# A change to a kernel

A Trainium2 kernel in raw Bass. Each change is traced through the code before it is run; then its result is given, and at the end why.

## The inputs

From the reference program:

~~~python
kernel_name = 'mk_lm_tower_d1_tok_ids1024_r4_21d450'
~~~

The reference program's inputs, by name, type and shape:

~~~text
x: int32 [32, 256]
L0_tok_codebook: float32 [2048, 256]
L0_tok_W1: float32 [256, 1024]
L0_tok_b1: float32 [1024]
L0_tok_W2: float32 [1024, 256]
L0_tok_b2: float32 [256]
L0_attn_q_w: float32 [1024, 256]
L0_attn_k_w: float32 [256, 256]
L0_attn_v_w: float32 [256, 256]
L0_attn_o_w: float32 [256, 1024]
L0_attn_dw_r: float32 [256, 1, 7]
L0_attn_pw_r: float32 [256, 256]
L0_attn_dw_i: float32 [256, 1, 7]
L0_attn_pw_i: float32 [256, 256]
L0_attn_gate_w: float32 [256, 256]
L0_attn_alpha_raw: float32 [1]
L0_ffn_gate_weight: float32 [64, 256]
L0_ffn_e_bias: float32 [64]
L0_ffn_w1: float32 [64, 128, 256]
L0_ffn_w2: float32 [64, 256, 128]
L0_ffn_w3: float32 [64, 128, 256]
L0_ffn_shared_gate: float32 [256, 256]
L0_ffn_shared_up: float32 [256, 256]
L0_ffn_shared_down: float32 [256, 256]
~~~

## The kernel

This version passes the check below. Parts that the changes do not touch are left out, as marked.

~~~python
from contextlib import ExitStack
import numpy as np
import concourse.bass as bass
from concourse import mybir
F32 = mybir.dt.float32
F32R = mybir.dt.float32r
F16 = mybir.dt.float16
I32 = mybir.dt.int32
ALU = mybir.AluOpType
ACT = mybir.ActivationFunctionType
AX = mybir.AxisListType.X
P = 128
B, N, D = 32, 256, 256
T = B * N
TILES = T // P
DH = D // P
# ... lines 17 to 22 left out
TAPS = 7
# ... lines 24 to 26 left out
NH, NKV, HD = 16, 4, 64
GROUPS = TILES // 8
E, TOPK, NG, TG, FF, CAP = 64, 8, 8, 4, 128, 256
# ... lines 30 to 35 left out
CREDIT = 2
# ... lines 37 to 40 left out
class Chain:
    def __init__(self, eng, sem):
        self.eng, self.sem, self.n = eng, sem, 0
    def mark(self, ins):
        ins.then_inc(self.sem, 1)
        self.n += 1
        return self.n
    def reach(self, n):
        self.eng.wait_ge(self.sem, n)
    def link(self, ins):
        self.reach(self.mark(ins))
    def restart(self):
        self.reach(self.n)
        self.eng.sem_clear(self.sem)
# ... lines 55 to 91 left out
    before = (np.arange(NG)[None, :] < np.arange(NG)[:, None]).astype(float)
# ... lines 93 to 102 left out
def build(nc, d, out, sizes):
    ctx = ExitStack()
    with ctx:
        def sb(name, shape, dt=F32):
            return ctx.enter_context(nc.sbuf_tensor(name, shape, dt))
        def sem(name):
            return ctx.enter_context(nc.semaphore(name))
        k = Kept()
        k.dve_chain, k.act_chain, k.pool_chain = sem("dve_chain"), sem("act_chain"), sem("pool_chain")
        k.table = nc.dram_tensor("code_table", [CODES, 2 * D], F32)
        k.token_rows = nc.dram_tensor("token_rows", [T, XW], F32)
        k.z = sb("z", [P, TILES * D])
        k.const = sb("const", [P, sizes["c_f32"]])
        k.idft_high = sb("idft_high", [4 * HIGH, 2, 2, P])
        k.c16 = sb("c16", [P, sizes["c_f16"]], F16)
# ... lines 118 to 129 left out
        k.idx = sb("idx", [P, TILES], I32)
        k.alpha_raw = sb("alpha_raw", [P, 1])
# ... lines 132 to 145 stand in the diff
    def __init__(self, nc, tag):
        self.nc, self.tag, self.ctx = nc, tag, ExitStack()
    def __enter__(self):
        return self
    def __exit__(self, *a):
        return self.ctx.__exit__(*a)
    def sb(self, name, shape, dt=F32):
        return self.ctx.enter_context(self.nc.sbuf_tensor(f"{self.tag}_{name}", shape, dt))
    def bank(self, name, dt=F32):
        return self.ctx.enter_context(self.nc.psum_tensor(f"{self.tag}_ps_{name}", [P, 512], dt))
    def banks(self, name, n):
        return self.ctx.enter_context(self.nc.psum_tensor(f"{self.tag}_ps_{name}", [P, n, 512], F32))
    def sems(self, names):
        return [self.ctx.enter_context(self.nc.semaphore(f"{self.tag}_{n}")) for n in names.split()]
    def block(self):
        return self.ctx.enter_context(self.nc.Block())
def stage_a(nc, d, k):
    with Stage(nc, "a") as st:
        w1_loaded, w2_loaded, c_loaded = st.sems("w1_loaded w2_loaded c_loaded")
        codes_loaded = st.sems("codes0 codes1 codes2 codes3")
        row_stored = st.sems("row_stored0 row_stored1")
        stages = st.sems("up_done gelu_done down_done row_read var_ready rstd_ready row_ready")
        up_done, gelu_done, down_done, row_read, var_ready, rstd_ready, row_ready = stages
        up = [st.bank(f"up{i}") for i in range(2)]
        down = [st.bank(f"down{i}") for i in range(2)]
# ... lines 171 to 184 left out
        def _(sp):
            for s in stages:
                sp.sem_inc(s, CREDIT)
# ... lines 188 to 195 left out
            sp.dma_start(b2, d["tok_b2"].partition_broadcast(P)).then_inc(w2_loaded, 16)
            for g in range(1, 4):
                load_codes(g)
            sp.dma_start(k.const[:, :], d["c_f32"]).then_inc(c_loaded, 16)
            sp.dma_start(k.idft_high[:, :, :, :], d["c_high"].rearrange("p (a b c) -> p a b c", a=2, b=2)
                         ).then_inc(c_loaded, 16)
# ... lines 202 to 207 stand in the diff
                for r in range(4):
                    sp.wait_ge(row_ready, done(g * 4 + r))
                    sp.dma_start(k.table[bass.ds(g * 512 + r * P, P), :], rows[r % 2]).then_inc(row_stored[r % 2], 16)
# ... lines 211 to 213 left out
        def _(pe):
            def body(g):
                for h in range(HC):
                    pe.wait_ge(gelu_done, done(g * HC + (h - 2)))
                    for c in range(DH):
                        mm = nc.tensor.matmul(up[h % 2][:, :], w1[:, c, h * P:(h + 1) * P],
                                              codes_T[:, c, bass.ds(g * 512, 512)], start=c == 0, stop=c == DH - 1)
                    mm.then_inc(up_done, 1)
                for r in range(4):
                    if r == 0:
                        pe.wait_ge(gelu_done, done(g * HC + (HC - 1)))
                        pe.wait_ge(w2_loaded, 16 * 2)
                    pe.wait_ge(row_read, done(g * 4 + (r - 2)))
                    for h in range(HC):
                        mm = nc.tensor.matmul(down[r % 2][:, 0:D], hid[:, h, r * P:(r + 1) * P], w2[:, h, :],
# ... lines 229 to 238 left out
        def _(act):
            act.wait_ge(w1_loaded, 16 * 2)
            with act.Fori(0, 4) as g:
                for h in range(HC):
# ... lines 243 to 245 left out
                    nc.scalar.activation(hid[:, h, :], up[h % 2][:, :], ACT.Gelu_apprx_tanh,
                                         bias=b1[:, h:h + 1]).then_inc(gelu_done, 1)
            act.wait_ge(c_loaded, 16 * 5)
            nc.scalar.activation(k.alpha[:, 0:1], k.alpha_raw[:, :], ACT.Sigmoid)
        @block.gpsimd
        def _(pool):
            pool.wait_ge(c_loaded, 16 * 5)
            with pool.Fori(0, 8) as i:
                for par in range(2):
                    pool.wait_ge(var_ready, done(2 * i + par))
                    pool.sem_inc(k.pool_waited, 1)
                    nc.gpsimd.tensor_tensor(rstd[par], veps[par], k.cols[:, 4:5], ALU.pow).then_inc(rstd_ready, 1)
        @block.vector
        def _(dve):
            ch = Chain(dve, k.dve_chain)
            dve.wait_ge(w2_loaded, 16 * 2)
            with dve.Fori(0, 4) as g:
                for r in range(4):
# ... lines 264 to 266 left out
                    nc.vector.tensor_tensor(row[:, D:2 * D], down[r % 2][:, 0:D], b2, ALU.add).then_inc(row_read, 1)
# ... lines 268 to 273 left out
                                                    ALU.subtract, ALU.mult))
                    nc.vector.tensor_tensor(row[:, D:2 * D], row[:, 0:D], row[:, D:2 * D], ALU.add).then_inc(row_ready, 1)
# ... lines 276 to 291 stand in the diff
        conv = [st.sb(f"conv{i}", [P, DH, 2, 8, HIGH]) for i in range(2)]
        act_in = [st.sb(f"gelu{i}", [P, DH, 2, 2, 4 * HIGH]) for i in range(2)]
# ... lines 294 to 301 left out
        BATCHES, PAIRS = B, B // 2
        @block.sync
# ... lines 304 to 312 stand in the diff
                nc.gpsimd.tensor_copy(tile_idx[slot][:, :], k.idx[:, bass.ds(s * 2, 2)]).then_inc(idx_ready, 1)
                pool.wait_ge(idx_ready, s + 1)
                pool.sem_inc(k.pool_waited, 1)
                for t in range(2):
                    nc.gpsimd.indirect_dma_start(rows[slot][:, t, :], None, k.table[:, :],
                                                 bass.IndirectOffsetOnAxis(ap=tile_idx[slot][:, t:t + 1], axis=0),
                                                 bounds_check=CODES - 1).then_inc(rows_gathered[slot], 16)
            def z_add(s, c):
                pool.wait_ge(summed, done(s))
                pool.sem_inc(k.pool_waited, 1)
                nc.gpsimd.tensor_tensor(k.z[:, bass.ds(s * 2 * D, 2 * D)], k.z[:, bass.ds(s * 2 * D, 2 * D)],
                                        total[c % 4][:, :], ALU.add).then_inc(z_done, 1)
            def free_slot(s):
                pool.wait_ge(dft_done, done(s))
                pool.sem_inc(k.pool_waited, 1)
                pool.wait_ge(kept, done(s))
                pool.sem_inc(k.pool_waited, 1)
            for c in range(4):
                gather(c, c)
            for c in range(4):
                free_slot(c)
                gather(c + 4, c)
# ... lines 335 to 344 left out
        def _(pe):
            def spectrum(i, c):
                s, slot = 4 * i + c, c % 4
                pe.wait_ge(rows_gathered[slot], i * 32 + 32 * (c // 4 + 1))
                pe.wait_ge(high_copied, done(s - 1))
# ... lines 350 to 353 left out
                mm.then_inc(dft_done, 1)
            def gate_up(pair):
                pe.wait_ge(low_copied, done(2 * pair + 1))
                pe.wait_ge(gate_ready, done(pair - 1))
                for o in range(DH):
                    for c in range(DH):
                        mean = k.low_T[:, c, bass.ds(pair * 4 * LOWC, 4 * LOWC)].rearrange("p (q n) -> p q n", n=2 * LOW)[:, :, 0]
                        mm = nc.tensor.matmul(gate_ps[:, o * 8:(o + 1) * 8], gate_w[:, c, o * P:(o + 1) * P], mean,
                                              start=c == 0, stop=c == DH - 1)
                mm.then_inc(gate_mm, 1)
            def gate_turn(s, u, pair):
                pe.wait_ge(gate_ready, done(pair))
                pe.wait_ge(gate_copied, done(s - 1))
# ... lines 367 to 371 left out
                mm.then_inc(gate_turned, 1)
            def mixing(s, u, pair, pair_par):
                if u == 0:
                    pe.wait_ge(gelu_done, done(pair))
                pe.wait_ge(mixed_copied, done(s - 2))
                for r in range(2):
                    for c in range(DH):
                        mm = nc.tensor.matmul(mix_ps[0:4 * HIGH, u, r * D:(r + 1) * D], act_in[pair_par][:, c, r, u, :],
                                              pw[:, r, c, :], start=c == 0, stop=c == DH - 1)
                mm.then_inc(mixed, 1)
            def inverse(s, u):
                pe.wait_ge(mixed_copied, done(s))
                pe.wait_ge(summed, done(s - 2))
# ... lines 385 to 388 left out
                mm.then_inc(back_mm, 1)
            def body(i, j, last=PAIRS):
# ... lines 391 to 401 left out
                inverse(s, 0)
# ... lines 403 to 409 stand in the diff
            for c in range(2):
# ... lines 411 to 418 left out
        def _(act):
            def unpack(s, slot, u, pair, pair_par):
                act.wait_ge(dft_done, done(s))
                spec = spec_ps[:, :, 0:2 * SPEC].rearrange("p c (t n) -> p c t n", t=2)
                nc.scalar.activation(k.low_T[:, :, bass.ds(s * 2 * LOWC, 2 * LOWC)].rearrange("p c (t n) -> p c t n", t=2),
                                     spec[:, :, :, 0:LOWC], ACT.Copy).then_inc(low_copied, 1)
                act.wait_ge(conv_done, done(pair - 2))
# ... lines 426 to 429 left out
                ins.then_inc(high_copied, 1)
                nc.scalar.activation(k.z[:, bass.ds(s * 2 * D, 2 * D)].rearrange("p (t n) -> p t n", t=2),
                                     rows[slot][:, :, D:2 * D], ACT.Copy).then_inc(kept, 1)
            def tap0(s, pair, pair_par):
                act.wait_ge(high_copied, done(s))
                act.wait_ge(gelu_done, done(pair - 2))
# ... lines 436 to 440 left out
                last.then_inc(first_tap, 1)
            def gate_fn(pair):
                act.wait_ge(gate_mm, done(pair))
                act.wait_ge(gate_turned, done(2 * pair - 1))
                nc.scalar.activation(spread[:, :, :], gate_ps[:, 0:DH * 8].unsqueeze(2).to_broadcast([P, DH * 8, CHUNK]),
                                     ACT.Tanh, scale=0.5 / CHUNK).then_inc(gate_ready, 1)
            def gate_copy(s, slot, first=False):
                act.wait_ge(gate_turned, done(s))
                if not first:
                    act.wait_ge(summed, done(s - 4))
                nc.scalar.activation(gate[slot][:, :], turn_ps[:, :], ACT.Copy).then_inc(gate_copied, 1)
            def gelu(pair, pair_par, first=False):
                act.wait_ge(conv_done, done(pair))
                if not first:
                    act.wait_ge(mixed, done(pair * 2 - 3))
                nc.scalar.activation(act_in[pair_par][:, :, :, :, :].rearrange("p c r u n -> p (c r u n)"),
                                     conv[pair_par][:, :, :, :, :].rearrange("p c r q l -> p (c r q l)"), ACT.Gelu
                                     ).then_inc(gelu_done, 1)
            def mix_copy(s, u):
                act.wait_ge(mixed, done(s))
                act.wait_ge(back_mm, done(s - 2))
                nc.scalar.activation(mix[u][:, :, :].rearrange("p r n -> p (r n)"), mix_ps[0:4 * HIGH, u, :],
                                     ACT.Copy).then_inc(mixed_copied, 1)
            def body(i, j, last=PAIRS):
# ... lines 465 to 476 left out
                    tap0(s + 5, pair + 2, j % 2)
# ... lines 478 to 484 stand in the diff
                    unpack(2 * pair + u, 2 * pair + u, u, pair, pair)
# ... lines 486 to 497 left out
        def _(dve):
            ch = Chain(dve, k.dve_chain)
            def convolve(pair, par, marks, taps):
                if taps[0] == 1:
                    dve.wait_ge(first_tap, done(pair))
                for tap in taps:
                    for g in range(4):
# ... lines 505 to 508 left out
                        ins = nc.vector.scalar_tensor_tensor(
                            out=acc, in0=high[par][:, c, r, :, :, tap:tap + HIGH].rearrange("p u q l -> p (u q) l"),
                            scalar=dw[:, r, c, tap:tap + 1], in1=acc, op0=ALU.mult, op1=ALU.add)
                        if tap == TAPS - 1 and g == 3:
                            ins.then_inc(conv_done, 1)
                        else:
                            marks[g] = ch.mark(ins)
            def sum_up(s, slot):
                dve.wait_ge(back_mm, done(s))
                dve.wait_ge(gate_copied, done(s))
                if not (isinstance(s, int) and s < 4):
                    dve.wait_ge(z_done, done(s - 4))
                nc.vector.scalar_tensor_tensor(out=total[slot][:, :], in0=gate[slot][:, :], scalar=1.0,
                                               in1=back_ps[:, slot % 2, :], op0=ALU.add, op1=ALU.mult).then_inc(summed, 1)
# ... lines 523 to 529 left out
                    convolve(pair + 1, (j + 1) % 2, marks, (4, 5, 6))
                sum_up(s, 2 * j % 4)
# ... lines 532 to 538 stand in the diff
            ch.restart()
            rounds = PAIRS // 2 - 1
# ... lines 541 to 545 left out
                body(rounds, j, last=2 - j)
            sum_up(BATCHES - 1, 3)
# ... lines 548 to 562 stand in the diff
        v = [st.sb(f"v{i}", [P, NKV * HD]) for i in range(2)]
        prob = st.sb("prob", [P, 4, 4, P])
# ... lines 565 to 569 left out
        vals = st.sb("vals", [P, NH // 2, P])
# ... lines 571 to 573 left out
        INV = 1.0 / float(np.sqrt(HD))
        @block.sync
# ... lines 576 to 583 stand in the diff
                for par in range(2):
                    g = 2 * i + par
                    pool.wait_ge(kv_mm, done(g - 2))
                    pool.sem_inc(k.pool_waited, 1)
                    nc.gpsimd.tensor_copy(rows[par][:, :, :], k.low_T[:, :, bass.ds(g * P, P)]).then_inc(rows_ready, 1)
        @block.tensor
        def _(pe):
            def q_product(g, par):
# ... lines 592 to 594 left out
                for hp in range(NH // 2):
                    for c in range(DH):
                        mm = nc.tensor.matmul(psA[:, hp // 4, hp % 4 * P:(hp % 4 + 1) * P], q_w[:, c, hp * P:(hp + 1) * P],
                                              rows[par][:, c, :], start=c == 0, stop=c == DH - 1)
                mm.then_inc(q_mm, 1)
            def kv_products(g, par):
                pe.wait_ge(out_copied, done(g - 2))
                pe.wait_ge(low_scaled, done(g - 1))
                for j in range(NKV):
                    for c in range(DH):
                        nc.tensor.matmul(psA[:, 2, j * P:(j + 1) * P], k_w[:, c, j * P:(j + 1) * P], rows[par][:, c, :],
                                         start=c == 0, stop=c == DH - 1)
                for c in range(DH):
                    nc.tensor.matmul(psA[:, 3, 0:NKV * HD], rows[par][:, c, :], v_w[:, c, :], start=c == 0, stop=c == DH - 1)
                for c in range(DH):
                    mm = nc.tensor.transpose(psA[:, 3, NKV * HD + c * P:NKV * HD + (c + 1) * P], rows[par][:, c, :], k.ident)
# ... lines 611 to 630 left out
            def values(g, par, more):
# ... lines 632 to 635 left out
                for jj in range(2):
                    for parity in range(2):
                        for half in range(2):
                            j = 2 * jj + half
                            mm = nc.tensor.matmul(psA[parity * HD:(parity + 1) * HD, jj, half * 2 * P:(half + 1) * 2 * P],
                                                  v[par][:, j * HD:(j + 1) * HD],
# ... lines 642 to 644 left out
            def out_product(g):
                pe.wait_ge(values_act, done(g))
                pe.wait_ge(values_dve, done(g))
                for hp in range(NH // 2):
                    mm = nc.tensor.matmul(psA[:, 2, 0:D], vals[:, hp, :], o_w[:, hp, :], start=hp == 0, stop=hp == NH // 2 - 1)
                mm.then_inc(out_mm, 1)
            def body(g, par, more=True):
# ... lines 652 to 655 left out
                    kv_products(g + 1, 1 - par)
                values(g, par, more)
# ... lines 658 to 664 stand in the diff
                    mm = nc.tensor.matmul(psA[:, hp // 4, hp % 4 * P:(hp % 4 + 1) * P], q_w[:, c, hp * P:(hp + 1) * P],
                                          rows[0][:, c, :], start=c == 0, stop=c == DH - 1)
# ... lines 667 to 675 left out
        def _(act):
# ... lines 677 to 680 left out
            def low_scale(g, par):
                act.wait_ge(kv_copied, done(g))
                act.wait_ge(out_copied, done(g - 2))
                nc.scalar.activation(low_rows[par][:, :], psA[:, 3, NKV * HD:], ACT.Copy, scale=k.alpha[:, 0:1]
                                     ).then_inc(low_scaled, 1)
            def exps(g):
                for n in range(4):
                    act.wait_ge(max_ready, done(g * 4 + n))
                    for i in range(4):
                        ins = nc.scalar.activation(prob[:, n, i, :], prob[:, n, i, :], ACT.Exp, scale=INV,
                                                   bias=shift[:, n, i:i + 1], accum_out=rsum[:, n, i:i + 1])
                    ins.then_inc(exp_done, 1)
            def body(g, par, more=True):
# ... lines 694 to 703 left out
                act.wait_ge(out_mm, done(g - 1))
                nc.scalar.activation(vals[:, 0:4, :].rearrange("p h n -> p (h n)"), psA[:, 0, :], ACT.Copy
                                     ).then_inc(values_act, 1)
                if more:
                    exps(g + 1)
            q_copy(0, 0)
            act.wait_ge(kv_copied, done(0))
            nc.scalar.activation(low_rows[0][:, :], psA[:, 3, NKV * HD:], ACT.Copy, scale=k.alpha[:, 0:1]
                                 ).then_inc(low_scaled, 1)
            exps(0)
# ... lines 714 to 719 left out
        def _(dve):
            ch = Chain(dve, k.dve_chain)
            def kv_copy(g, par):
                dve.wait_ge(kv_mm, done(g))
                nc.vector.tensor_copy(kT[par][:, :, :].rearrange("p j n -> p (j n)"), psA[:, 2, :])
                nc.vector.tensor_copy(v[par][:, :], psA[:, 3, 0:NKV * HD]).then_inc(kv_copied, 1)
# ... lines 726 to 741 left out
            def body(g, par, more=True):
# ... lines 743 to 754 left out
                    row_max(g + 1)
                dve.wait_ge(out_mm, done(g))
                dve.wait_ge(low_scaled, done(g))
                nc.vector.scalar_tensor_tensor(out=k.att[:, bass.ds(g * D, D)], in0=psA[:, 2, 0:D], scalar=k.alpha[:, 0:1],
                                               in1=low_rows[par][:, :], op0=ALU.mult, op1=ALU.subtract).then_inc(out_copied, 1)
            kv_copy(0, 0)
            row_max(0)
            ch.restart()
            with dve.Fori(0, GROUPS // 2 - 1) as i:
                for par in range(2):
# ... lines 765 to 769 left out
def stage_d(nc, d, k, out):
    QT = 4
    STEPS = TILES // QT
    QE = QT * E
# ... lines 774 to 780 stand in the diff
                         "counted total_ready up_mm silu_done hidden_ready down_mm out_ready rows_ready pow_done split_done weights_split weighted")
# ... lines 782 to 791 stand in the diff
        xT_hi = [st.sb(f"xT_hi{i}", [P, DH, QT * P], F32R) for i in range(2)]
# ... lines 793 to 808 left out
        sel = st.sb("sel", [P, QE], F16)
        before = st.sb("before", [P, E], F16)
# ... lines 811 to 815 left out
        route_ps, count_ps = st.bank("route"), st.bank("count")
# ... lines 817 to 819 left out
        def _(sp):
            for s in stages:
# ... lines 822 to 831 stand in the diff
                    sp.wait_ge(rows_ready, done(s))
                    sp.wait_ge(x_ready, done(s))
                    sp.dma_start(k.token_rows[bass.ds(s * QT * P, QT * P), :].rearrange("(t p) n -> p t n", p=P),
                                 x[c][:, :, :]).then_inc(rows_stored[c], 16)
                    sp.wait_ge(out_ready, done(s))
                    sp.dma_start(out[bass.ds(s * QT * P, QT * P), :].rearrange("(t p) n -> p t n", p=P),
                                 res[par][:, :, :]).then_inc(out_stored[par], 16)
            for s in rows_stored:
                sp.wait_ge(s, 16 * (ROUNDS + 1))
            for s in out_stored:
                sp.wait_ge(s, 16 * (STEPS // 2 + 1))
        @block.gpsimd
        def _(pool):
            pool.wait_ge(k.trash_zeroed, 1)
            pool.dma_start(out[T:T + CAP, :].rearrange("(t p) n -> p t n", p=P),
                           k.zeros.rearrange("p (t n) -> p t n", t=HALVES)).then_inc(k.trash_stored, 16)
            def norm_factors(s):
                pool.wait_ge(var_ready, done(s))
                pool.sem_inc(k.pool_waited, 1)
                pool.wait_ge(x_ready, done(s - 1))
                pool.sem_inc(k.pool_waited, 1)
# ... lines 853 to 857 left out
                pool.sem_inc(k.pool_waited, 1)
                nc.gpsimd.tensor_tensor(shift[:, :], neg_mean[:, :], rstd[:, :], ALU.mult).then_inc(rstd_ready, 1)
            def split_x(s, par):
                pool.wait_ge(xT_ready, done(s))
                pool.sem_inc(k.pool_waited, 1)
                pool.wait_ge(up_mm, done(2 * s - 3))
                pool.sem_inc(k.pool_waited, 1)
# ... lines 865 to 868 left out
            def weights(s, slot):
                w = x[slot][:, :, D:XW]
                pool.wait_ge(weighted, done(s))
                pool.sem_inc(k.pool_waited, 1)
# ... lines 873 to 875 left out
                nc.gpsimd.tensor_tensor(w, w, winv[:, :].unsqueeze(2).to_broadcast([P, QT, E]), ALU.mult).then_inc(rows_ready, 1)
            def totals(s):
                pool.wait_ge(chosen, done(s))
                pool.sem_inc(k.pool_waited, 1)
                pool.wait_ge(counts_mm, done(s))
                pool.sem_inc(k.pool_waited, 1)
                for t in range(QT - 1):
                    ch.link(nc.gpsimd.tensor_tensor(before[:, :], before[:, :], sel[:, t * E:(t + 1) * E], ALU.add))
                nc.gpsimd.tensor_tensor(before[:, :], before[:, :], sel[:, (QT - 1) * E:QT * E], ALU.add).then_inc(total_ready, 1)
# ... lines 885 to 888 left out
            pool.wait_ge(counts_zeroed, 2)
# ... lines 890 to 909 left out
        def _(pe):
# ... lines 911 to 943 left out
            def down_product(s, par, tiles):
                if tiles[0] == 0:
                    pe.wait_ge(hidden_ready, done(s * 2 + 1))
                for t in tiles:
                    for f in range(2):
                        mm = nc.tensor.matmul(x_ps[:, t // 2, t % 2 * D:(t % 2 + 1) * D], hidden[par][:, f, t * P:(t + 1) * P],
                                              down[:, f, :], start=f == 0, stop=f == 1)
                if tiles[-1] == QT - 1:
                    mm.then_inc(down_mm, 1)
            def count(s):
# ... lines 954 to 956 left out
                for t in range(QT):
                    to = count_ps[:, t * E:(t + 1) * E]
                    nc.tensor.matmul(to, k.ones, before[:, :], start=True, stop=False)
                    for u in range(t):
                        nc.tensor.matmul(to, k.ones, sel[:, u * E:(u + 1) * E], start=False, stop=False)
                    mm = nc.tensor.matmul(to, k.tri, sel[:, t * E:(t + 1) * E], start=False, stop=True)
                mm.then_inc(counts_mm, 1)
            def body(i, c, left=STEPS):
# ... lines 965 to 973 left out
                if left > 1:
# ... lines 975 to 988 stand in the diff
                    body(i, c)
# ... lines 990 to 992 left out
        def _(act):
            def normalise(i, c):
# ... lines 995 to 997 left out
                for t in range(QT):
                    ins = nc.scalar.activation(x[slot][:, t, 0:D], h[slot][:, t, :], ACT.Identity, scale=rstd[:, t:t + 1],
                                               bias=shift[:, t:t + 1])
                ins.then_inc(x_ready, 1)
            def turn_copy(s, par):
                act.wait_ge(turned, done(s))
                act.wait_ge(up_mm, done(2 * s - 3))
                for to in (xT[par], xT_hi[par]):
                    ins = nc.scalar.activation(to[:, :, :].rearrange("p c n -> p (c n)"),
# ... lines 1007 to 1016 left out
            def body(i, c, left=STEPS):
# ... lines 1018 to 1022 left out
                    normalise(i, c + 2)
                if left > 1:
                    score(s + 1, nxt)
                    silu_fn(s + 1, 0)
            normalise(0, 0)
            normalise(0, 1)
            act.wait_ge(turned, done(0))
            for to in (xT[0], xT_hi[0]):
                ins = nc.scalar.activation(to[:, :, :].rearrange("p c n -> p (c n)"),
# ... lines 1032 to 1041 left out
        def _(dve):
# ... lines 1043 to 1045 left out
            def token_norm(s, slot):
                dve.wait_ge(low_mm, done(s))
                dve.wait_ge(rstd_ready, done(s - 1))
                for b in range(2):
                    ch.mark(tt(h[slot][:, 2 * b:2 * b + 2, :].rearrange("p t n -> p (t n)"), low_ps[:, b, :],
                               k.z[:, bass.ds(s * QT * D + b * 2 * D, 2 * D)], ALU.add))
                ch.reach(ch.n)
                for t in range(QT):
                    ins = nc.vector.bn_stats(stats[:, t, :], h[slot][:, t, :])
                    if t == 0:
                        ins.then_inc(h_ready, 1)
                    else:
                        ch.mark(ins)
                ch.reach(ch.n)
                for t in range(QT):
                    ins = nc.vector.bn_aggr(mv[:, t, :], stats[:, t, :])
                ins.then_inc(var_ready, 1)
# ... lines 1063 to 1088 left out
            def choose(s):
                ch.reach(ch.n)
                ch.link(nc.vector.scalar_tensor_tensor(
                    out=biased[:, :].rearrange("p (g e) -> p g e", e=E // NG),
                    in0=l3[:, :].unsqueeze(2).to_broadcast([P, QT * NG, E // NG]), scalar=float(TG),
                    in1=biased[:, :].rearrange("p (g e) -> p g e", e=E // NG), op0=ALU.is_lt, op1=ALU.mult))
                for t in range(QT):
                    ch.mark(nc.vector.max(best[:, t, :], biased[:, t * E:(t + 1) * E]))
                ch.reach(ch.n)
                for t in range(QT):
                    ch.mark(nc.vector.match_replace(taken[:, t * E:(t + 1) * E], best[:, t, :],
                                                    biased[:, t * E:(t + 1) * E], NEG))
# ... lines 1101 to 1115 left out
            def result(i, c):
# ... lines 1117 to 1120 left out
                    ins = tt(res[par][:, 2 * b:2 * b + 2, :].rearrange("p t n -> p (t n)"), x_ps[:, b, :],
                             h[c][:, 2 * b:2 * b + 2, :].rearrange("p t n -> p (t n)"), ALU.add)
# ... lines 1123 to 1129 stand in the diff
            nc.vector.memset(before[:, :], 0.0).then_inc(counts_zeroed, 1)
# ... lines 1131 to 1137 stand in the diff
                    token_norm(s + 2, (c + 2) % ROUND)
                act_mul(s, par, 1)
                rank_groups(s, par)
                choose(s)
                weigh(s, c, par)
                if left > 1:
# ... lines 1144 to 1156 stand in the diff
                for c in range(ROUND):
                    body(i, c)
# ... lines 1159 to 1162 left out
def stage_e(nc, d, k, out):
    PAIRS, LEAD, AHEAD, ROUND = E // 2, 4, 3, 4
    LOOPS = (PAIRS - LEAD) // 2
    with Stage(nc, "e") as st:
        w_loaded = st.sems("w_loaded0 w_loaded1 w_loaded2 w_loaded3")
        gathered = st.sems("gathered0 gathered1 gathered2 gathered3")
        added = st.sems("added0 added1")
        stages = st.sems("indices_ready gi_ready counts_mm counts_copied bounds_ready tile_found picked compared turned xT_ready "
                         "gate_mm up_mm gate_ready hidden_ready down_mm weights_ready scaled")
        (indices_ready, gi_ready, counts_mm, counts_copied, bounds_ready, tile_found, picked, compared, turned, xT_ready,
         gate_mm, up_mm, gate_ready, hidden_ready, down_mm, weights_ready, scaled) = stages
        cts = st.sb("cts", [P, P], F16)
        bounds = st.sb("bounds", [P, 2])
        hot = st.sb("hot", [P, CAP], F16)
# ... lines 1177 to 1196 left out
        def _(sp):
            for s in stages:
                sp.sem_inc(s, CREDIT)
            def load(i, c):
                sp.dma_start(w[c][:, :], d["experts"][bass.ds(ROUND * i + c, 1), :, :].rearrange("a p n -> p (a n)")
                             ).then_inc(w_loaded[c], 16)
# ... lines 1203 to 1209 left out
        def _(pool):
            def gather(i, c):
                s, slot = ROUND * i + c, c % ROUND
                pool.wait_ge(gi_ready, done(s))
                pool.sem_inc(k.pool_waited, 1)
                if not (isinstance(s, int) and s < ROUND):
                    pool.wait_ge(turned, done(s - ROUND))
                    pool.sem_inc(k.pool_waited, 1)
# ... lines 1218 to 1221 left out
            def add(i, c):
                s, par = ROUND * i + c, c % 2
                pool.wait_ge(scaled, done(s))
                pool.sem_inc(k.pool_waited, 1)
                if not (isinstance(s, int) and s == 0):
                    pool.wait_ge(added[1 - par], 64 * i + 32 * ((c + 1) // 2))
                    pool.sem_inc(k.pool_waited, 1)
# ... lines 1229 to 1245 left out
            for s in added:
                pool.wait_ge(s, 32 * (E // 2))
        @block.tensor
        def _(pe):
# ... lines 1250 to 1277 left out
            def expand(i, c):
# ... lines 1279 to 1281 left out
                pe.wait_ge(w_loaded[slot], 16 * i + 16 * (c // ROUND + 1))
# ... lines 1283 to 1314 left out
        def _(act):
# ... lines 1316 to 1328 left out
            def gate_fn(s, par):
                act.wait_ge(gate_mm, done(s))
                act.wait_ge(hidden_ready, done(s - 2))
                nc.scalar.activation(gate[par][:, :], gate_ps[:, 0:CAP], ACT.Silu).then_inc(gate_ready, 1)
# ... lines 1333 to 1363 left out
        def _(dve):
# ... lines 1365 to 1404 left out
            def act_mul(i, c):
                s, par = ROUND * i + c, c % 2
                dve.wait_ge(gate_ready, done(s))
# ... lines 1408 to 1442 left out
def kernel(x, L0_tok_codebook, L0_tok_W1, L0_tok_b1, L0_tok_W2, L0_tok_b2, L0_attn_q_w, L0_attn_k_w, L0_attn_v_w,
# ... lines 1444 to 1454 left out
    dw = _np.stack([a_(L0_attn_dw_r)[:, 0], a_(L0_attn_dw_i)[:, 0]]).reshape(2, DH, P, TAPS).transpose(2, 0, 1, 3)
    k_T = a_(L0_attn_k_w).reshape(NKV, 1, HD, D).repeat(2, 1).reshape(NKV * 2 * HD, D).T
# ... lines 1457 to 1482 left out
~~~

## The check

Each version is built for the chip and then run in the instruction-level simulator with its race detector on. The run must end, and the outputs must be finite and agree with the reference within bounds. A version can fail by a data race, a semaphore race, a deadlock, NaN or inf, wrong values, a read of memory that it has not written, or a refusal by the build. The simulator fills memory that was never written with NaN and refuses most reads of bytes that still belong to an earlier tile.

## Change 1, to the kernel above

~~~diff
--- before.py
+++ after.py
@@ -132,14 +132,28 @@
         k.alpha = sb("alpha", [P, 1])
         k.low_T = sb("low_T", [P, DH, TILES * LOWC])
         k.att = sb("att", [P, GROUPS * D])
-        k.counts = sb("counts", [P, 1 + E * TILES], F16)
+        k.counts = sb("counts", [P, 2 + E * TILES], F16)
         k.gather_idx = sb("gather_idx", [P, E, HALVES], I32)
         k.scatter_idx = sb("scatter_idx", [P, E, HALVES], I32)
         k.zeros = sb("zeros", [P, HALVES * D])[:, :]
         k.trash_zeroed, k.trash_stored, k.pool_waited = sem("trash_zeroed"), sem("trash_stored"), sem("pool_waited")
-        stage_a(nc, d, k)
-        stage_b(nc, d, k)
-        stage_c(nc, d, k)
+        k.b_loaded, k.c_loaded, k.d_loaded = sem("b_loaded"), sem("c_loaded"), sem("d_loaded")
+        k.route = sb("route", [P, DH, E])
+        k.shared = sb("shared", [P, DH, 2 * D])
+        k.down = sb("down", [P, DH, D])
+        k.bias = sb("bias", [P, E])
+        k.o_w = k.counts[:, 0:NH * D].bitcast(F32).rearrange("p (c n) -> p c n", c=NH // 2)
+        with Stage(nc, "cw") as cw:
+            k.q_w = cw.sb("q_w", [P, DH, NH * HD])
+            k.k_w = cw.sb("k_w", [P, DH, NKV * 2 * HD])
+            k.v_w = cw.sb("v_w", [P, DH, NKV * HD])
+            with Stage(nc, "bw") as bw:
+                k.pw = bw.sb("pw", [P, 2, DH, D])
+                k.gate_w = bw.sb("gate_w", [P, DH, D])
+                k.dw = bw.sb("dw", [P, 2, DH, TAPS])
+                stage_a(nc, d, k)
+                stage_b(nc, d, k)
+            stage_c(nc, d, k)
         stage_d(nc, d, k, out)
         stage_e(nc, d, k, out)
 class Stage:
@@ -202,6 +216,9 @@
             sp.dma_start(k.c16[:, :], d["c_f16"]).then_inc(c_loaded, 16)
             sp.dma_start(k.idx[:, :], d["x"]).then_inc(c_loaded, 16)
             sp.dma_start(k.alpha_raw[:, :], d["alpha_raw"].partition_broadcast(P)).then_inc(c_loaded, 16)
+            sp.dma_start(k.pw[:, :, :, :], d["pw_T"].rearrange("r (c p) n -> p r c n", p=P)).then_inc(k.b_loaded, 16)
+            sp.dma_start(k.gate_w[:, :, :], d["gate_wT"].rearrange("(c p) n -> p c n", p=P)).then_inc(k.b_loaded, 16)
+            sp.dma_start(k.dw[:, :, :, :], d["dw"].rearrange("p (r c t) -> p r c t", r=2, c=DH)).then_inc(k.b_loaded, 16)
             for s in row_stored:
                 sp.sem_inc(s, 16)
             with sp.Fori(0, 4) as g:
@@ -276,16 +293,14 @@
                 ch.restart()
 def stage_b(nc, d, k):
     with Stage(nc, "b") as st:
-        w_loaded, pads_zeroed = st.sems("w_loaded pads_zeroed")
+        pads_zeroed = st.sems("pads_zeroed")[0]
         rows_gathered = st.sems("rows_gathered0 rows_gathered1 rows_gathered2 rows_gathered3")
         idx_ready = st.sems("idx_ready")[0]
-        stages = st.sems("dft_done gate_mm gate_turned mixed back_mm low_copied high_copied first_tap gate_ready gate_copied "
-                         "gelu_done mixed_copied conv_done summed z_done kept")
-        (dft_done, gate_mm, gate_turned, mixed, back_mm, low_copied, high_copied, first_tap, gate_ready, gate_copied,
-         gelu_done, mixed_copied, conv_done, summed, z_done, kept) = stages
-        pw = st.sb("pw", [P, 2, DH, D])
-        gate_w = st.sb("gate_w", [P, DH, D])
-        dw = st.sb("dw", [P, 2, DH, TAPS])
+        stages = st.sems("kept dft_done gate_mm gate_turned mixed back_mm low_copied high_copied first_tap gate_ready gate_copied "
+                         "gelu_done mixed_copied conv_done summed z_done")
+        (kept, dft_done, gate_mm, gate_turned, mixed, back_mm, low_copied, high_copied, first_tap, gate_ready, gate_copied,
+         gelu_done, mixed_copied, conv_done, summed, z_done) = stages
+        pw, gate_w, dw = k.pw, k.gate_w, k.dw
         rows = [st.sb(f"rows{i}", [P, 2, 2 * D]) for i in range(4)]
         tile_idx = [st.sb(f"tile_idx{i}", [P, 2], I32) for i in range(4)]
         high = [st.sb(f"high{i}", [P, DH, 2, 2, 4, PAD + HIGH]) for i in range(2)]
@@ -304,9 +319,8 @@
         def _(sp):
             for s in stages:
                 sp.sem_inc(s, CREDIT)
-            sp.dma_start(pw[:, :, :, :], d["pw_T"].rearrange("r (c p) n -> p r c n", p=P)).then_inc(w_loaded, 16)
-            sp.dma_start(gate_w[:, :, :], d["gate_wT"].rearrange("(c p) n -> p c n", p=P)).then_inc(w_loaded, 16)
-            sp.dma_start(dw[:, :, :, :], d["dw"].rearrange("p (r c t) -> p r c t", r=2, c=DH)).then_inc(w_loaded, 16)
+            for w, name in ((k.q_w, "q_T"), (k.k_w, "k_T"), (k.v_w, "v_T"), (k.o_w, "o_T")):
+                sp.dma_start(w[:, :, :], d[name].rearrange("(c p) n -> p c n", p=P)).then_inc(k.c_loaded, 16)
         @block.gpsimd
         def _(pool):
             def gather(s, slot):
@@ -403,7 +417,7 @@
                 if last > 1:
                     gate_turn(s + 3, 1, pair + 1)
                 inverse(s + 1, 1)
-            pe.wait_ge(w_loaded, 16 * 3)
+            pe.wait_ge(k.b_loaded, 16 * 3)
             for c in range(4):
                 spectrum(0, c)
             gate_up(0)
@@ -478,7 +492,7 @@
                 if last > 1:
                     gate_copy(s + 3, nxt + 1)
                     gelu(pair + 1, (j + 1) % 2)
-            act.wait_ge(w_loaded, 16 * 3)
+            act.wait_ge(k.b_loaded, 16 * 3)
             act.wait_ge(pads_zeroed, 2)
             for pair in range(2):
                 for u in range(2):
@@ -532,7 +546,7 @@
             for t in range(2):
                 nc.vector.memset(high[t][:, :, :, :, :, 0:PAD].rearrange("p c r u q l -> p (c r u q) l"), 0.0
                                  ).then_inc(pads_zeroed, 1)
-            dve.wait_ge(w_loaded, 16 * 3)
+            dve.wait_ge(k.b_loaded, 16 * 3)
             convolve(0, 0, [0] * 4, range(1, TAPS))
             for j in range(2):
                 body(0, j)
@@ -548,15 +562,11 @@
             ch.restart()
 def stage_c(nc, d, k):
     with Stage(nc, "c") as st:
-        w_loaded = st.sems("w_loaded")[0]
         stages = st.sems("rows_ready q_mm kv_mm q_copied kv_copied scores_mm biased max_ready exp_done normed turned "
                          "turned_act turned_dve values_mm values_act values_dve out_mm out_copied low_scaled")
         (rows_ready, q_mm, kv_mm, q_copied, kv_copied, scores_mm, biased, max_ready, exp_done, normed, turned,
          turned_act, turned_dve, values_mm, values_act, values_dve, out_mm, out_copied, low_scaled) = stages
-        q_w = st.sb("q_w", [P, DH, NH * HD])
-        k_w = st.sb("k_w", [P, DH, NKV * 2 * HD])
-        v_w = st.sb("v_w", [P, DH, NKV * HD])
-        o_w = st.sb("o_w", [P, NH // 2, D])
+        q_w, k_w, v_w, o_w = k.q_w, k.k_w, k.v_w, k.o_w
         rows = [st.sb(f"rows{i}", [P, DH, P]) for i in range(2)]
         qT = [st.sb(f"qT{i}", [P, NH // 2, P]) for i in range(2)]
         kT = [st.sb(f"kT{i}", [P, NKV, P]) for i in range(2)]
@@ -576,8 +586,9 @@
         def _(sp):
             for s in stages:
                 sp.sem_inc(s, CREDIT)
-            for w, name in ((q_w, "q_T"), (k_w, "k_T"), (v_w, "v_T"), (o_w, "o_T")):
-                sp.dma_start(w[:, :, :], d[name].rearrange("(c p) n -> p c n", p=P)).then_inc(w_loaded, 16)
+            for w, name in ((k.route, "route_T"), (k.shared, "shared_T"), (k.down, "down_T")):
+                sp.dma_start(w[:, :, :], d[name].rearrange("(c p) n -> p c n", p=P)).then_inc(k.d_loaded, 16)
+            sp.dma_start(k.bias[:, :], d["e_bias"].partition_broadcast(P)).then_inc(k.d_loaded, 16)
         @block.gpsimd
         def _(pool):
             with pool.Fori(0, GROUPS // 2) as i:
@@ -658,7 +669,7 @@
                 if more:
                     scores(g + 1, 1 - par)
                 out_product(g)
-            pe.wait_ge(w_loaded, 16 * 4)
+            pe.wait_ge(k.c_loaded, 16 * 4)
             pe.wait_ge(rows_ready, done(0))
             for hp in range(NH // 2):
                 for c in range(DH):
@@ -774,7 +785,7 @@
     ROUND = 4
     ROUNDS = STEPS // ROUND
     with Stage(nc, "d") as st:
-        w_loaded, counts_zeroed = st.sems("w_loaded counts_zeroed")
+        counts_zeroed = st.sems("counts_zeroed")[0]
         rows_stored = st.sems("rows_stored0 rows_stored1 rows_stored2 rows_stored3")
         out_stored = st.sems("out_stored0 out_stored1")
         stages = st.sems("low_mm h_ready var_ready rstd_ready x_ready turned xT_ready route_mm scores_ready chosen counts_mm "
@@ -782,10 +793,7 @@
         (low_mm, h_ready, var_ready, rstd_ready, x_ready, turned, xT_ready, route_mm, scores_ready, chosen, counts_mm,
          counted, total_ready, up_mm, silu_done, hidden_ready, down_mm, out_ready, rows_ready, pow_done,
          split_done, weights_split, weighted) = stages
-        route = st.sb("route", [P, DH, E])
-        shared = st.sb("shared", [P, DH, 2 * D])
-        down = st.sb("down", [P, DH, D])
-        bias = st.sb("bias", [P, E])
+        route, shared, down, bias = k.route, k.shared, k.down, k.bias
         h = [st.sb(f"h{i}", [P, QT, D]) for i in range(ROUND)]
         x = [st.sb(f"x{i}", [P, QT, XW]) for i in range(ROUND)]
         xT = [st.sb(f"xT{i}", [P, DH, QT * P]) for i in range(2)]
@@ -822,10 +830,6 @@
                 sp.sem_inc(s, CREDIT)
             for s in rows_stored + out_stored:
                 sp.sem_inc(s, 16)
-            sp.dma_start(route[:, :, :], d["route_T"].rearrange("(c p) n -> p c n", p=P)).then_inc(w_loaded, 16)
-            sp.dma_start(shared[:, :, :], d["shared_T"].rearrange("(c p) n -> p c n", p=P)).then_inc(w_loaded, 16)
-            sp.dma_start(down[:, :, :], d["down_T"].rearrange("(c p) n -> p c n", p=P)).then_inc(w_loaded, 16)
-            sp.dma_start(bias[:, :], d["e_bias"].partition_broadcast(P)).then_inc(w_loaded, 16)
             with sp.Fori(0, ROUNDS) as i:
                 for c in range(ROUND):
                     s, par = ROUND * i + c, c % 2
@@ -975,14 +979,14 @@
                     up(s + 1, nxt, 0)
                 down_product(s, par, (2, 3))
                 count(s)
-            pe.wait_ge(w_loaded, 16 * 4)
-            pe.wait_ge(counts_zeroed, 2)
-            pe.wait_ge(weights_split, 2 + CREDIT)
+            pe.wait_ge(k.d_loaded, 16 * 4)
             low_bins(0, 0)
             low_bins(0, 1)
             turn(0, 0)
             routing(0, 0)
+            pe.wait_ge(weights_split, 2 + CREDIT)
             up(0, 0, 0)
+            pe.wait_ge(counts_zeroed, 2)
             low_bins(0, 2)
             with pe.Fori(0, ROUNDS - 1) as i:
                 for c in range(ROUND):
@@ -1123,7 +1127,7 @@
                 ins.then_inc(out_ready, 1)
             def count(s):
                 dve.wait_ge(counts_mm, done(s))
-                to = k.counts[:, 1:].rearrange("p (e t) -> p t e", e=E)[:, bass.ds(s * QT, QT), :]
+                to = k.counts[:, 1:1 + E * TILES].rearrange("p (e t) -> p t e", e=E)[:, bass.ds(s * QT, QT), :]
                 nc.vector.tensor_scalar(to, count_ps[:, 0:QE].rearrange("p (t e) -> p t e", t=QT), COUNT_MAX, None, ALU.min
                                         ).then_inc(counted, 1)
             ch.link(nc.vector.memset(k.zeros, 0.0))
@@ -1131,7 +1135,7 @@
             nc.vector.memset(k.counts[:, 0:1], 0.0).then_inc(counts_zeroed, 1)
             nc.vector.memset(l3[:, :], 0.0).then_inc(k.trash_zeroed, 1)
             ch.restart()
-            dve.wait_ge(w_loaded, 16 * 4)
+            dve.wait_ge(k.d_loaded, 16 * 4)
             def body(i, c, left=STEPS):
                 s, par = ROUND * i + c, c % 2
                 if left > 2:
@@ -1144,13 +1148,13 @@
                     act_mul(s + 1, 1 - par, 0)
                 result(i, c)
                 count(s)
+            token_norm(0, 0)
+            token_norm(1, 1)
             flat = [q[:, :, :].rearrange("p c n -> p (c n)") for q in (shared, shared_hi, shared_lo)]
             nc.vector.tensor_copy(flat[1], flat[0]).then_inc(weights_split, 1)
             dve.wait_ge(weights_split, 1 + CREDIT)
             tt(flat[2], flat[0], shared_hi[:, :, :].bitcast(F32).rearrange("p c n -> p (c n)"), ALU.subtract
                ).then_inc(weights_split, 1)
-            token_norm(0, 0)
-            token_norm(1, 1)
             act_mul(0, 0, 0)
             ch.restart()
             with dve.Fori(0, ROUNDS - 1) as i:
~~~

### Trace

1. Hunks in order.
 - build: `counts` grows from 1+E*TILES to 2+E*TILES. New semaphores are `k.b_loaded`, `k.c_loaded`, `k.d_loaded`. Route, shared, down and bias become kept buffers. `k.o_w` is an F32 view of `k.counts`. `cw` (q_w, k_w, v_w) and `bw` (pw, gate_w, dw) enclose the stages.
 - stage_a sync: three loads for stage b on `k.b_loaded`.
 - stage_b: local `w_loaded` goes, `kept` moves to the head of the credit list, and weights come from `k`. Sync loads the stage c weights on `k.c_loaded`. PE, ACT and DVE wait for `k.b_loaded` 48.
 - stage_c: local weights and `w_loaded` go. Sync loads the stage d weights on `k.d_loaded`. PE waits for `k.c_loaded` 64.
 - stage_d: local weights and loads go. PE and DVE wait for `k.d_loaded` 64. PE's `weights_split` and `counts_zeroed` waits move later, `count` gets an explicit end index, and two `token_norm` calls move ahead of the weight split.

2. Shape of the alias. E*TILES = 64*64 = 4096, so `counts` has 4098 F16 elements, 8196 bytes per partition, a whole number of 4-byte words. `k.counts[:, 0:NH * D]` is 4096 F16 = 2048 F32 = [P, 8, 256]. The old `o_w` was [P, NH//2, D] = [P, 8, 256], and `o_T` arranged with p=128 gives c = 1024/128 = 8. The operand of `out_product` is `o_w[:, hp, :]`, F32 in SBUF, at a multiple of 4 bytes from the view's start. The old 8194-byte row would not have divided by 4; the added element fixes that.

3. Does anything write `counts` while it holds `o_w`? The printed writes are the memset of `k.counts[:, 0:1]` and `count`, both in stage_d. The last `o_w` read is PE's `out_product` in stage_c, whose `out_mm` is waited for by DVE before its last `out_copied`; the stage d writes are DVE's own and come later. The view closes. `1:1 + E * TILES` is 4096 elements, so the (e t) split still divides; an unadjusted `1:` would have had 4097. Stage e's reads of `counts` are left out.

4. Who writes the moved weights before use? pw, gate_w and dw: 3 loads, 48, waited for in stage_b by `pe`, `act` and `dve` with `k.b_loaded, 16 * 3`. q, k, v, o: 4 loads, 64, waited for by PE, which alone reads them. Route, shared, down, bias: 4 loads, 64, waited for by PE and DVE. Each wait is for the full total, so partial counts cannot mislead. The old names vanished, so every old wait on them is in the diff.

5. Lifetimes. `bw` is closed after stage_b and its bytes go to stage_c; `cw` after stage_c. The loads are waited for before then. No load targets bytes that an earlier stage owns, since these buffers are allocated before stage_a.

6. Space. q, k, v are 8192+4096+2048 = 14336 bytes; the stage d weights are 512+4096+2048+256 = 6912; the stage b weights are 4096+2048+112 = 6256. Stage b grows by 21248 bytes and stage a by 27504. Stage d, with its four 4 KiB `h`, four 5 KiB `x` and doubled xT, hidden and res buffers, grows only by two bytes. The sizes of `const` and `c16` are not printed, so no total can be formed; stage b's printed buffers are clearly smaller than stage d's.

7. Stage d start. PE: low_bins(0,0), low_bins(0,1), turn(0,0), routing(0,0), then the split wait. DVE: memsets, token_norm(0,0), token_norm(1,1), then the split. Can they block? token_norm(1) waits for `low_mm` of 1, which precedes turn on PE, and `rstd_ready` of 0, which Pool makes from `var_ready` of 0. ACT's normalise(0,1) needs var_ready of 1, before the split on DVE. turn needs normalise(0,0). DVE then reaches the split with no wait on routing, and `up` is released at 4 = credit 2 + two increments. Nothing in the printed order forms a cycle. `before` is first read in `count`, after `counts_zeroed, 2`. The DVE split keeps its `weights_split, 1 + CREDIT` wait between the copy and the subtraction that reads it.

8. DVE chain. `ch.restart()` precedes token_norm as before, and the next restart still follows `act_mul(0, 0, 0)`. The split adds no mark. The second token_norm waits for rstd_ready of 0, which follows the first bn_aggr, before its shared `stats` is rewritten.

9. A removed side effect: the old `w_loaded` loads were issued after all of SP's credits, so waiting for them also ordered an engine after every credit. Now `b_loaded` comes from stage a. Does each increment in stage b still follow its credit? PE waits for `high_copied` of -1, which only the credit supplies, so kept through high_copied are credited. ACT waits for `conv_done` of -2, value 1, covering first_tap, gate_ready, gate_copied, gelu_done and mixed_copied. `inverse(0)` waits for `summed` of -2, covering summed. `kept` at its old last place would have been uncovered with ACT four increments ahead; at the head it is covered by dft_done.

10. `z_done` is now the last credit. Pool's first z_add follows `summed` of 0, hence the credit of summed, but no printed wait orders it after the credit of z_done. DVE's first wait is at s=4: value 3, from credit 2 + one add, or on paper from three adds with the credit still pending. sum_up 0..3 skip the wait, so three adds can come first. Either way the first add has happened, since Pool's adds are counted in order, so the bytes of `total` are safe. SP's credit stands one instruction behind that of summed. The pairing of increments stays a possible semaphore race; lines of the Pool loop that might add order are left out.

11. Stages c and d, same question. In c, `kv_products` waits for `low_scaled` of g-1; for group 0 that is the last credit, so it covers the list if the prologue calls it (left out). In d, PE's wait for `weights_split` at 4 needs both SP's 2 and DVE's 2, and DVE's own wait at 3 needs SP's 2, so PE and DVE are then behind all credits but `weighted`. Whether DVE's `weigh` can gain three increments before Pool's first wait turns on lines that are left out; token_norm's wait on rstd_ready limits the lead.

12. Weighing. Loads, alias, lifetimes and start order close. The riskiest new access is `o_w` inside `counts`, closed by `pe.wait_ge(k.c_loaded, 16 * 4)` and by stage d's writes coming after stage c. The one open suspicion is the credit of `z_done`, a semaphore race that is possible rather than certain and harms no data. The forecast is a narrow pass, with a semaphore race as the runner-up.

Verdict before the run: it passes the check (chance of passing: 60 in 100).

### Result

The version failed with a semaphore race.

~~~text
SemaphoreRace: DVE (I-1533) waits for semaphore $146 b_z_done >= 2, which can be met by SP (I-495) (incremented it to 2) and also by Pool (I-626) (incremented it to 3), Pool (I-660) (incremented it to 4), Pool (I-696) (incremented it to 5): on hardware the wait may pass after either.
~~~

## Trying a fix

Step 10 of the trace already found this fault. SP (I-495) is the late credit of `z_done`, to 2; Pool's I-626, I-660 and I-696 are adds to 3, 4 and 5. DVE's wait, I-1533, is `done(s - 4)` at 2, so likely for s = 3. `weighted`, last in stage d, may be exposed likewise.

~~~diff
--- before.py
+++ after.py
@@ -298,7 +298,7 @@
         idx_ready = st.sems("idx_ready")[0]
         stages = st.sems("kept dft_done gate_mm gate_turned mixed back_mm low_copied high_copied first_tap gate_ready gate_copied "
-                         "gelu_done mixed_copied conv_done summed z_done")
+                         "gelu_done mixed_copied z_done conv_done summed")
         (kept, dft_done, gate_mm, gate_turned, mixed, back_mm, low_copied, high_copied, first_tap, gate_ready, gate_copied,
-         gelu_done, mixed_copied, conv_done, summed, z_done) = stages
+         gelu_done, mixed_copied, z_done, conv_done, summed) = stages
         pw, gate_w, dw = k.pw, k.gate_w, k.dw
         rows = [st.sb(f"rows{i}", [P, 2, 2 * D]) for i in range(4)]
@@ -790,8 +790,8 @@
         out_stored = st.sems("out_stored0 out_stored1")
         stages = st.sems("low_mm h_ready var_ready rstd_ready x_ready turned xT_ready route_mm scores_ready chosen counts_mm "
-                         "counted total_ready up_mm silu_done hidden_ready down_mm out_ready rows_ready pow_done split_done weights_split weighted")
+                         "counted total_ready up_mm silu_done hidden_ready down_mm out_ready rows_ready pow_done split_done weighted weights_split")
         (low_mm, h_ready, var_ready, rstd_ready, x_ready, turned, xT_ready, route_mm, scores_ready, chosen, counts_mm,
          counted, total_ready, up_mm, silu_done, hidden_ready, down_mm, out_ready, rows_ready, pow_done,
-         split_done, weights_split, weighted) = stages
+         split_done, weighted, weights_split) = stages
         route, shared, down, bias = k.route, k.shared, k.down, k.bias
         h = [st.sb(f"h{i}", [P, QT, D]) for i in range(ROUND)]
~~~

`inverse(0, 0)` waits for `summed` at 1, which only the credit can supply. With `z_done` credited before it, PE's `back_mm`, DVE's first sum and Pool's first add all follow that credit. In stage d the DVE wait for `weights_split` at 3 now covers `weighted`. Counts and space stay as they were. What remains is a fault in stages c to e that the first one hid, above all where prologue lines are left out. Chance of passing: 80 in 100.

The patched version passed the check.

The run confirms that the reordered credits remove the reported race; the patched version was not run on a chip. The patch cures the fault and gives up nothing of the change. Placing `z_done` beside `kept` at the head would serve as well. "exposed likewise" is a guess at left-out lines: step 11 left the lead of `weigh` over Pool's first wait open. The hunk for `weighted` was not run alone, so its need is not proven.

## Why change 1 failed

The rule comes from the message: a wait that unordered increments can meet in more than one way is a semaphore race, even if the data are safe. An increment that the wait did not count is safe if it is ordered after the wait or after the increments that the wait counted.

In the passing kernel SP issued the `w_loaded` loads after all credits, and DVE waited for 48 before its first sum. That put every add of Pool behind every credit, wherever a semaphore stood in the list.

By the code a chip would not be harmed through this pair (not run): at s = 3 the slot `total[3]` has no earlier user, and at later waits a late credit only means that more adds have finished.

The trace in hindsight. Step 10 found the right semaphore and the missing order, then lost the verdict. It said "DVE's first wait is at s=4" and "sum_up 0..3 skip the wait". The skip tests `isinstance(s, int) and s < 4`, so a register `s` does not take it; the reported target of 2 is `done(-1)`, s = 3. That call's form is partly in left-out lines, but the s = 4 wait traced in the step already showed two ways to be met.

The step went on to "so the bytes of `total` are safe" and step 12 to "harms no data", answering a data question where the check also fails semaphore races. Step 12's "possible rather than certain" does not help under this check, which reports the missing order itself. Step 12 also called it "the one open suspicion", though step 11 had left the same question open. Step 9 had named the lost ordering correctly.

On that question the patched version passed with stage c's credit list unchanged. In stage d it moved `weighted` ahead of `weights_split`; whether stage d fails without that move was not run.

To carry over. When the loads behind a wait that also ordered engines after SP's initial credits are moved to an earlier stage, check each credited semaphore, the last in the list above all, for a wait that the other engine's increments could meet without the credit. Such a wait is safe if the increments that it does not count come after the wait or after the ones that it counts; where a wait needs the credit and every increment made so far, as `weights_split` at 4 does, the two need no order between them. Harmless data do not close a semaphore race under this check.
